# A change to a kernel

A Trainium2 kernel in raw Bass. Each change is traced through the code before it is run; then its result is given, and at the end why.

## The inputs

From the reference program:

~~~python
kernel_name = 'mk_gnn_ffn_d1_gnn_r8_20da40'
~~~

The reference program's inputs, by name, type and shape:

~~~text
x: float32 [1250, 512]
src: int32 [20000]
dst: int32 [20000]
edge_weight1: float32 [20000, 1]
L0_gnn_eps: float32 [4]
L0_gnn_We: float32 [4, 1, 512]
L0_gnn_be: float32 [4, 512]
L0_gnn_W1: float32 [4, 512, 512]
L0_gnn_b1: float32 [4, 512]
L0_gnn_gamma: float32 [4, 512]
L0_gnn_beta: float32 [4, 512]
L0_gnn_W2: float32 [4, 512, 512]
L0_gnn_b2: float32 [4, 512]
L0_ffn_gate_w: float32 [64, 512]
L0_ffn_w1: float32 [64, 512, 256]
L0_ffn_w3: float32 [64, 512, 256]
L0_ffn_w2: float32 [64, 256, 512]
L0_ffn_sw1: float32 [512, 512]
L0_ffn_sw3: float32 [512, 512]
L0_ffn_sw2: float32 [512, 512]
~~~

## The kernel

This version passes the check below. Parts that the changes do not touch are left out, as marked.

~~~python
import concourse.bass as bass
from concourse import mybir
from contextlib import ExitStack
F32, BF16 = mybir.dt.float32, mybir.dt.bfloat16
I32, U32 = mybir.dt.int32, mybir.dt.uint32
ALU = mybir.AluOpType
ACT = mybir.ActivationFunctionType
AX = mybir.AxisListType
P = 128
N, D, E, L = 1250, 512, 20000, 4
NT = -(-N // P)
NP = NT * P
LAST = N - (NT - 1) * P
KC = D // P
EP = 125
EC = E // EP
BN_EPS = LN_EPS = 1e-5
HB = NT // 2
HALF_MAX = (E - 1) // P + 1 + HB - 1
MAIN = [-(-E * HB * P // N // P) + HB // 2 + 1 + 3, -(-E * (N - HB * P) // N // P) + HB // 2 + 3]
MT = sum(MAIN)
RING = 8
assert MT % RING == 0
OVER = [HALF_MAX - m for m in MAIN]
OV0 = [MT + RING, MT + RING + OVER[0]]
COLS = MT + RING + sum(OVER)
B_AT = 1024
ROWS = 160
RROWS = ROWS * NT + 16
NX, KX, HX = 64, 2, 256
CAP = 1024
SCALE = 2.5
XOVER = (N * KX - 1) // P
XT = NX + XOVER
XC = HX // P
WR = 4
REC = 4
class Chain:
    def __init__(self, engine, sem):
        self.engine, self.sem, self.base, self.n = engine, sem, 0, 0
    def __call__(self, instruction):
        self.mark(instruction)
        self.wait()
    def mark(self, instruction):
        instruction.then_inc(self.sem, 1)
        self.n += 1
    def count(self):
        return self.base + self.n
    def wait(self):
        self.engine.wait_ge(self.sem, self.count())
    def enter(self, i, per):
        self.before, self.per = self.base + self.n, per
        self.base, self.n = self.before + i * per, 0
    def leave(self, rounds):
        assert self.n == self.per, (self.n, self.per)
        self.base, self.n = self.before + rounds * self.per, 0
def at_least(engine, sem, value):
    if not isinstance(value, int) or value > 0:
        engine.wait_ge(sem, value)
def build(nc, x, src, dst, ew, eps, We, be, W1, b1, gamma, beta, W2, b2,
          gate_w, xw1, xw3, xw2, sw1, sw3, sw2, out, scratch):
    xb_dram, rec_dram, xn_dram, tok_dram, y_dram = scratch
    with ExitStack() as ctx:
        def sb(name, shape, dt=F32):
            return ctx.enter_context(nc.sbuf_tensor(name, shape, dt))
        def sem(name):
            return ctx.enter_context(nc.semaphore(name))
        def inside(buffer, layout):
            at, views = 0, []
            for parts, dims, dt in layout:
                n = 1
                for d in dims:
                    n *= d
                v = buffer[0:parts, at:at + n]
                at += n
                if dt is not F32:
                    v = v.bitcast(dt)
                if len(dims) > 1:
                    names = "abcd"[:len(dims)]
                    v = v.rearrange(f"p ({' '.join(names)}) -> p {' '.join(names)}", **dict(zip(names, dims)))
                views.append(v)
            return views
        turned = sb("turned", [P, KC * NP])
        hidden_ = sb("hidden_", [P, KC * NP])
        flight = sb("flight", [P, RING * D])
        rows = sb("rows", [P, 3 * D])
# ... lines 87 to 92 left out
        [xres] = inside(turned, [(P, (NT, D), F32)])
        [w3s] = inside(mixed, [(P, (KC, D), F32)])
        [cmpx] = inside(rows, [(P, (XOVER, NX), F32)])
        srcE, dstE, ewE, buckI, buckE, slotF, slotT, slotI, recE, memb, cumu = inside(
            turned, [(EP, (EC,), t) for t in (I32, I32, F32, I32, F32, F32, F32, U32)]
            + [(EP, (EC, REC), F32), (EP, (NT, EC), F32), (EP, (NT, EC), F32)])
        vrow, brow, rrow, tmpc, padrec, vrow0 = inside(
            hidden_, [(P, (COLS,), F32)] * 4 + [(P, (P, REC), F32), (1, (COLS,), F32)])
        lg, both, run, pos, slotm, oh0 = inside(
            flight, [(P, (NT, NX), F32), (P, (NT, NX), F32), (P, (NT + 1, NX), F32)] + [(P, (NT, NX), F32)] * 3)
        oh = [oh0, sb("oh1", [P, NT, NX])]
        xeT, sg, hh, hT, ysb = inside(
            hidden_, [(P, (2, KC, P), F32), (P, (2, HX), F32), (P, (2, HX), F32), (P, (2, XC, P), F32), (P, (WR, D), F32)])
        ident = sb("ident", [P, P])
        below = sb("below", [P, P])
        ones = sb("ones", [P, P])
        zeros_h = sb("zeros_h", [P, D], BF16)
        lane = sb("lane", [P, P])
        vrows = sb("vrows", [3 * L * KC, P])
        vecs = sb("vecs", [P, 3, L, KC])
        zrow = sb("zrow", [P, EC])
        rowtot = sb("rowtot", [EP, NT])
        prior = sb("prior", [EP, NT])
        cnt = sb("cnt", [P, NT])
        cntI = sb("cntI", [P, NT], I32)
        tiles = sb("tiles", [P, NT])
        TS = sb("TS", [P, NT])
        Dd = sb("Dd", [P, NT + 1])
        DD = sb("DD", [P, NT])
        bankI = sb("bankI", [P, COLS], I32)
        NCH = -(-COLS // P)
        rowsel = sb("rowsel", [P, NCH], U32)
        idxT = sb("idxT", [P, COLS], U32)
        wT = sb("wT", [P, COLS])
        dloc = sb("dloc", [P, COLS])
        rec4 = sb("rec4", [EP, 4, REC])
# ... lines 129 to 152 left out
        flagI = sb("flagI", [1, 2], I32)
# ... lines 154 to 171 left out
        tokid = sb("tokid", [P, NT], I32)
# ... lines 173 to 185 left out
        ps = ctx.enter_context(nc.psum_tensor("ps", [P, 8, D], F32))
        s_idle = sem("idle")
        s_const = sem("constants")
        s_zro = sem("zero_bf16")
        s_ldx = sem("x_loaded")
        s_lde = sem("edges_loaded")
        s_padm = sem("pad_records_made")
        s_padw = sem("pad_records_stored")
        s_slot = sem("slots_known")
        s_rot = sem("row_totals_known")
        s_cntp = sem("counts_summed")
        s_rowp = sem("row_numbers_known")
        s_rowt = sem("row_numbers_turned")
        s_rsel = sem("row_numbers_ready")
        s_c4 = sem("pool_copies")
        s_scat = sem("records_scattered")
        s_rowg = sem("record_rows_gathered")
        s_plane = sem("record_planes_turned")
        s_tab = sem("tile_tables_ready")
# ... lines 205 to 212 left out
        s_ldv = sem("vectors_loaded")
# ... lines 214 to 253 left out
        s_scx = sem("tokens_scattered")
# ... lines 255 to 287 left out
        s_fin = sem("final_sum")
        def hold(engine, s, value):
            engine.wait_ge(s, value)
            engine.sem_inc(s_idle, 1)
        def halves(l):
            return [(h, sum(MAIN[:h]), MAIN[h] // RING, MAIN[h] % RING) for h in range(2)]
        block = ctx.enter_context(nc.Block())
        @block.sync
        def _(sp):
            xr = x[0:(NT - 1) * P, :].rearrange("(t p) d -> p t d", p=P)
            sp.dma_start(dstE[:, :], dst.rearrange("(p c) -> p c", p=EP)).then_inc(s_lde, 16)
            sp.dma_start(srcE[:, :], src.rearrange("(p c) -> p c", p=EP)).then_inc(s_lde, 16)
            sp.dma_start(ewE[:, :], ew.rearrange("(p c) o -> p (c o)", p=EP)).then_inc(s_lde, 16)
            for v, a in enumerate((b1, gamma, beta)):
                sp.dma_start(vrows[v * L * KC:(v + 1) * L * KC, :], a.rearrange("l (c p) -> (l c) p", p=P)).then_inc(s_ldv, 16)
            sp.wait_ge(s_const, 1)
            sp.dma_start(hin[:, 0:NT - 1, :], xr).then_inc(s_ldx, 16)
            sp.dma_start(hin[0:LAST, NT - 1, :], x[(NT - 1) * P:N, :]).then_inc(s_ldx, 16)
            sp.dma_start(epsb[:, :], eps.partition_broadcast(P)).then_inc(s_ldx, 16)
            sp.wait_ge(s_padm, 1)
            full = RROWS // P
            sp.dma_start(rec_dram[0:full * P, :].rearrange("(r p) c -> p r c", p=P),
                         padrec[:, :, :].rearrange("p a b -> p (a b)").unsqueeze(1).broadcast_to([P, full, P * REC])
                         ).then_inc(s_padw, 16)
            sp.dma_start(rec_dram[full * P:RROWS, :],
                         padrec[0:RROWS - full * P, :, :].rearrange("p a b -> p (a b)")).then_inc(s_padw, 16)
            sp.dma_start(gw[:, :], gate_w).then_inc(s_gw, 16)
            sp.wait_ge(s_ztab, 1)
            sp.dma_start(tok_dram.rearrange("(p j) o -> p (j o)", p=P), ztab[:, :]).then_inc(s_ztw, 16)
            def load_expert(e, k, done):
                sp.dma_start(w13[:, k, :, 0, :], xw1[bass.ds(e, 1), :, :].rearrange("o (p k) n -> (o p) k n", k=KC)).then_inc(done, 16)
                sp.dma_start(w13[:, k, :, 1, :], xw3[bass.ds(e, 1), :, :].rearrange("o (p k) n -> (o p) k n", k=KC)).then_inc(done, 16)
                sp.dma_start(w2e[:, k, :, :], xw2[bass.ds(e, 1), :, :].rearrange("o (p k) n -> (o p) k n", k=XC)).then_inc(done, 16)
            sp.wait_ge(s_zro, 1)
            sp.dma_start(y_dram[NX * P:XT * P, :].rearrange("(p t) (a c) -> p (t a) c", p=P, a=2),
                         zeros_h[:, :].bitcast(F32).unsqueeze(1).broadcast_to([P, XOVER * 2, D // 2])).then_inc(s_yz, 16)
            for e in range(WR):
                load_expert(e, e, s_w[e])
# ... lines 326 to 352 left out
            def store_y(j, k):
                at_least(sp, s_yc, j + 1)
                sp.dma_start(y_dram[bass.ds(j * P, P), :], ysb[:, k, :]).then_inc(s_ys[k], 16)
            def expert_traffic(j, k):
                sp.wait_ge(s_g2, j - WR + 1)
                load_expert(j, k, s_w[k])
                if not isinstance(j, int) or j > WR:
                    store_y(j - WR - 1, (k - 1) % WR)
# ... lines 361 to 371 left out
                def traffic(o):
                    at_least(sp, s_va, o * 3)
                    e = sp.value_load(eovI[0:1, bass.ds(o, 1)], min_val=0, max_val=NX - 1)
                    load_expert(e, 0, s_vw)
                    sp.wait_ge(s_va, o * 3 + 3)
                    sp.dma_start(y_dram[bass.ds((o + NX) * P, P), :], ysb[:, 0, :]).then_inc(s_vs, 16)
# ... lines 378 to 384 left out
            sp.wait_ge(s_out, 16 * NT)
        @block.gpsimd
        def _(pool):
            nc.gpsimd.memset(hin[:, NT - 1, :], 0.0).then_inc(s_const, 1)
            nc.gpsimd.memset(padrec[:, :, :], 0.0).then_inc(s_c4, 1)
            pool.wait_ge(s_c4, 1)
            nc.gpsimd.memset(padrec[:, :, 1], 65536.0).then_inc(s_padm, 1)
            nc.gpsimd.memset(ones[:, :], 1.0).then_inc(s_c4, 1)
            nc.gpsimd.memset(ident[:, :], 0.0).then_inc(s_c4, 1)
            pool.wait_ge(s_c4, 3)
            nc.gpsimd.affine_select(out=below[:, :], in_=ones[:, :], compare_op=ALU.is_gt, fill=0.0, base=0,
                                    pattern=[[1, P]], channel_multiplier=-1).then_inc(s_const, 1)
            nc.gpsimd.affine_select(out=ident[:, :], in_=ident[:, :], compare_op=ALU.not_equal, fill=1.0, base=0,
                                    pattern=[[-1, P]], channel_multiplier=1).then_inc(s_const, 1)
            nc.gpsimd.iota(lane[:, :], [[1, P]], base=0, channel_multiplier=0,
                           allow_small_or_imprecise_dtypes=True).then_inc(s_const, 1)
            for a, n, v in ((0, MAIN[0], 0), (MAIN[0], MAIN[1], B_AT), (MT, RING, 0),
                            (OV0[0], OVER[0], MAIN[0]), (OV0[1], OVER[1], B_AT + MAIN[1])):
                nc.gpsimd.iota(vrow[:, a:a + n], [[1, n]], base=v, channel_multiplier=0,
                               allow_small_or_imprecise_dtypes=True).then_inc(s_const, 1)
            nc.gpsimd.affine_select(out=valid[:, :], in_=ones[:, 0:1], compare_op=ALU.is_gt, fill=0.0, base=LAST,
                                    pattern=[[0, 1]], channel_multiplier=-1).then_inc(s_const, 1)
            nc.gpsimd.iota(tokid[:, :], [[P, NT]], base=0, channel_multiplier=1).then_inc(s_const, 1)
            pool.wait_ge(s_slot, 1)
            pool.wait_ge(s_padw, 32)
            recs = rec_dram.rearrange("r (e c) -> (r e) c", c=REC)
            def scatter(i):
                nc.gpsimd.tensor_copy(rec4[:, :, :], recE[:, bass.ds(i * 4, 4), :]).then_inc(s_c4, 1)
                nc.gpsimd.tensor_copy(idx4[:, :], slotI[:, bass.ds(i * 4, 4)]).then_inc(s_c4, 1)
                hold(pool, s_c4, i * 2 + 5)
                for k in range(4):
                    pool.indirect_dma_start(recs, bass.IndirectOffsetOnAxis(ap=idx4[:, k:k + 1], axis=0),
                                            rec4[:, k, :], None).then_inc(s_scat, 16)
            scatter(0)
            with pool.Fori(1, EC // 4) as i:
                hold(pool, s_scat, 64 * i)
                scatter(i)
            pool.wait_ge(s_rsel, NCH)
            pool.wait_ge(s_scat, 64 * (EC // 4))
            for c in range(NCH):
                n = min(P, COLS - c * P)
                pool.indirect_dma_start(ring[0:n, c, :], None, rec_dram,
                                        bass.IndirectOffsetOnAxis(ap=rowsel[0:n, c:c + 1], axis=0)).then_inc(s_rowg, 16)
            pool.wait_ge(s_tab, 1)
            needed = [pool.value_load(flagI[0:1, h:h + 1], min_val=0, max_val=HALF_MAX) for h in range(2)]
            with pool.Fori(0, L) as l:
                hold(pool, s_st, (l + 1) * NT * 16)
                def gather(t, k):
                    hold(pool, s_free, l * MT + t + 1)
                    pool.indirect_dma_start(ring[:, k, :], None, xb_dram,
                                            bass.IndirectOffsetOnAxis(ap=cur[:, k:k + 1], axis=0)).then_inc(s_g[k], 16)
                for h, first, groups, rest in halves(l):
# ... lines 437 to 441 left out
                    with pool.If(needed[h] > MAIN[h]):
                        with pool.Fori(0, OVER[h]) as o:
                            hold(pool, s_ou[h], l * OVER[h] + o + 1)
                            nc.gpsimd.tensor_copy(ovi[:, :], idxT[:, bass.ds(o + OV0[h], 1)]).then_inc(s_oi[h], 1)
                            hold(pool, s_oi[h], l * OVER[h] + o + 1)
                            pool.indirect_dma_start(ovx[:, :], None, xb_dram,
                                                    bass.IndirectOffsetOnAxis(ap=ovi[:, :], axis=0)).then_inc(s_og[h], 16)
            pool.wait_ge(s_ztw, 16)
            pool.wait_ge(s_tabx, 1)
            for k in range(KX):
                for t in range(NT):
                    n = min(P, N - t * P)
                    pool.indirect_dma_start(tok_dram, bass.IndirectOffsetOnAxis(ap=tabx[0:n, k, t:t + 1], axis=0),
                                            tokid[0:n, t:t + 1], None).then_inc(s_scx, 16)
            pool.wait_ge(s_tok, 16)
            pool.wait_ge(s_xnw, 16 * NT)
            def tokens(g):
                if not isinstance(g, int):
                    hold(pool, s_tx, g * WR)
                nc.gpsimd.tensor_copy(icur[:, :], tokT[:, bass.ds(g * WR, WR)]).then_inc(s_ic, 1)
                hold(pool, s_ic, g + 1)
                for k in range(WR):
                    pool.indirect_dma_start(xe[:, k, :], None, xn_dram,
                                            bass.IndirectOffsetOnAxis(ap=icur[:, k:k + 1], axis=0)).then_inc(s_xg[k], 16)
# ... lines 466 to 472 left out
                def over_tokens(o):
                    if not isinstance(o, int):
                        hold(pool, s_vp, o * 4)
                    nc.gpsimd.tensor_copy(icur[:, 0:1], tokT[:, bass.ds(o + NX, 1)]).then_inc(s_vi, 1)
                    hold(pool, s_vi, o + 1)
                    pool.indirect_dma_start(xe[:, 0, :], None, xn_dram,
                                            bass.IndirectOffsetOnAxis(ap=icur[:, 0:1], axis=0)).then_inc(s_vg, 16)
# ... lines 480 to 492 left out
        @block.scalar
        def _(act):
            chain = Chain(act, s_act)
            act.wait_ge(s_ln, 1)
            nc.scalar.activation(t1[:, :], t0[:, :], ACT.Sqrt).then_inc(s_lnq, 1)
            act.wait_ge(s_tab, 3)
            nc.scalar.copy(cur[:, :], idxT[:, 0:RING]).then_inc(s_first, 1)
            act.wait_ge(s_first, 1)
            act.sem_inc(s_free, RING)
            needed = [act.value_load(flagI[0:1, h:h + 1], min_val=0, max_val=HALF_MAX) for h in range(2)]
            with act.Fori(0, L) as l:
                def message(t, k):
                    act.wait_ge(s_y, (l * MT + t + 1) * 2)
                    nc.scalar.activation(ring[:, k, :], ring[:, k, :], ACT.Relu).then_inc(s_m, 1)
                    nc.scalar.copy(cur[:, k:k + 1], idxT[:, bass.ds(t + RING, 1)]).then_inc(s_m, 1)
                use = 0
                for h, first, groups, rest in halves(l):
# ... lines 510 to 555 left out
            def turned(j, k):
                act.wait_ge(s_tx, j + 1)
                at_least(act, s_g1, j - 1)
                nc.scalar.copy(xeT[:, k % 2, :, :].rearrange("p k n -> p (k n)"), ps[:, k % 2, :]).then_inc(s_xt, 1)
            def sigmoid(j, k):
                act.wait_ge(s_g1, j + 1)
                at_least(act, s_hh, j - 1)
                nc.scalar.activation(sg[:, k % 2, :], ps[:, 2 + k % 2, 0:HX], ACT.Sigmoid).then_inc(s_sig, 1)
            def result(j, k, turn):
                act.wait_ge(s_g2, j + 1)
                at_least(act, s_ys[k], turn * 16)
                nc.scalar.copy(ysb[:, k, :], ps[:, 6 + k % 2, :]).then_inc(s_yc, 1)
            def step(g, k):
                j = g * WR + k
                static = isinstance(j, int)
                if not static or j < NX:
                    sigmoid(j, k)
                if not static or j + 1 < NX:
                    turned(j + 1, (k + 1) % WR)
                if not static or j >= 2:
                    result(j - 2, (k - 2) % WR, g + (k - 2) // WR)
# ... lines 577 to 588 left out
                def over_act(o):
                    act.wait_ge(s_vp, o * 4 + 1)
                    nc.scalar.copy(xeT[:, 0, :, :].rearrange("p k n -> p (k n)"), ps[:, 0, :]).then_inc(s_va, 1)
                    act.wait_ge(s_vp, o * 4 + 2)
                    nc.scalar.activation(sg[:, 0, :], ps[:, 2, 0:HX], ACT.Sigmoid).then_inc(s_va, 1)
                    act.wait_ge(s_vp, o * 4 + 4)
                    at_least(act, s_vs, o * 16)
                    nc.scalar.copy(ysb[:, 0, :], ps[:, 6, :]).then_inc(s_va, 1)
# ... lines 597 to 600 left out
        def _(dve):
            chain = Chain(dve, s_dve)
            V = nc.vector
            def rsqrt_step():
                chain(V.reciprocal(t1[:, :], t1[:, :]))
                chain(V.tensor_tensor(t2[:, :], t1[:, :], t1[:, :], ALU.mult))
                chain(V.tensor_tensor(t2[:, :], t2[:, :], t0[:, :], ALU.mult))
                chain(V.tensor_scalar(t2[:, :], t2[:, :], -0.5, 1.5, ALU.mult, ALU.add))
                chain(V.tensor_tensor(t1[:, :], t1[:, :], t2[:, :], ALU.mult))
            V.memset(zeros_h[:, :], 0.0).then_inc(s_zro, 1)
            V.memset(ztab[:, :], 0).then_inc(s_ztab, 1)
            chain(V.memset(zrow[:, :], 0.0))
            dve.wait_ge(s_lde, 48)
            chain.mark(V.memset(recE[:, :, 3], 0.0))
            chain.mark(V.tensor_copy(recE[:, :, 0], srcE[:, :]))
            chain.mark(V.tensor_copy(recE[:, :, 1], dstE[:, :]))
            chain.mark(V.tensor_copy(recE[:, :, 2], ewE[:, :]))
            chain(V.tensor_scalar(buckI[:, :], dstE[:, :], 7, None, ALU.arith_shift_right))
            chain(V.tensor_copy(buckE[:, :], buckI[:, :]))
            for b in range(NT):
                chain(V.tensor_scalar(memb[:, b, :], buckE[:, :], float(b), None, ALU.is_equal))
                chain(V.tensor_tensor_scan(cumu[:, b, :], memb[:, b, :], zrow[0:EP, :], 0.0, ALU.add, ALU.add))
            V.tensor_copy(rowtot[:, :], cumu[:, :, EC - 1]).then_inc(s_rot, 1)
            dve.wait_ge(s_cntp, 2)
            chain(V.tensor_copy(prior[:, :], ps[0:EP, 0, 0:NT]))
            chain(V.tensor_copy(cnt[:, :], ps[:, 1, 0:NT]))
            for b in range(NT):
                chain(V.tensor_scalar(slotT[:, :], cumu[:, b, :], prior[:, b:b + 1], float(b * ROWS * P - 1), ALU.add, ALU.add))
                chain(V.tensor_tensor(slotT[:, :], slotT[:, :], memb[:, b, :], ALU.mult))
                if b == 0:
                    chain(V.tensor_copy(slotF[:, :], slotT[:, :]))
                else:
                    chain(V.tensor_tensor(slotF[:, :], slotF[:, :], slotT[:, :], ALU.add))
            V.tensor_copy(slotI[:, :], slotF[:, :]).then_inc(s_slot, 1)
            chain(V.tensor_scalar(tiles[:, :], cnt[:, :], float(P - 1), None, ALU.add))
            chain(V.tensor_copy(cntI[:, :], tiles[:, :]))
            chain(V.tensor_scalar(cntI[:, :], cntI[:, :], 7, None, ALU.arith_shift_right))
            chain(V.tensor_copy(tiles[:, :], cntI[:, :]))
            for h in range(2):
                s = slice(h * HB, (h + 1) * HB)
                chain(V.tensor_tensor_scan(TS[:, s], tiles[:, s], zrow[:, 0:HB], float(h * B_AT), ALU.add, ALU.add))
            chain(V.tensor_scalar(flagI[0:1, 0:1], TS[0:1, HB - 1:HB], 0.0, None, ALU.add))
            chain(V.tensor_scalar(flagI[0:1, 1:2], TS[0:1, NT - 1:NT], float(-B_AT), None, ALU.add))
            chain(V.tensor_tensor(TS[:, :], TS[:, :], tiles[:, :], ALU.subtract))
            chain(V.memset(Dd[:, 0:1], 0.0))
            dve.wait_ge(s_const, 9)
            chain(V.scalar_tensor_tensor(Dd[:, 1:NT + 1], lane[:, 0:NT], float(ROWS), TS[:, :], ALU.mult, ALU.subtract))
            chain(V.tensor_tensor(DD[:, :], Dd[:, 1:NT + 1], Dd[:, 0:NT], ALU.subtract))
            chain(V.tensor_scalar(brow[:, :], vrow[:, :], 0.0, -1.0, ALU.mult, ALU.add))
            chain(V.tensor_copy(rrow[:, :], vrow[:, :]))
            for b in range(NT):
                chain(V.scalar_tensor_tensor(brow[:, :], vrow[:, :], TS[:, b:b + 1], brow[:, :], ALU.is_ge, ALU.add))
                chain(V.tensor_scalar(tmpc[:, :], vrow[:, :], TS[:, b:b + 1], DD[:, b:b + 1], ALU.is_ge, ALU.mult))
                chain(V.tensor_tensor(rrow[:, :], rrow[:, :], tmpc[:, :], ALU.add))
            V.tensor_copy(vrow0[:, :], rrow[0:1, :]).then_inc(s_rowp, 1)
            dve.wait_ge(s_rowt, 1)
            for c in range(NCH):
                n = min(P, COLS - c * P)
                V.tensor_copy(rowsel[0:n, c:c + 1], ps[0:n, 2, c:c + 1]).then_inc(s_rsel, 1)
            chain(V.tensor_scalar(tmpc[:, :], vrow[:, :], float(B_AT), float(-HB), ALU.is_ge, ALU.mult))
            chain(V.tensor_tensor(tmpc[:, :], tmpc[:, :], brow[:, :], ALU.add))
            V.tensor_copy(bankI[:, :], tmpc[:, :]).then_inc(s_tab, 1)
            dve.wait_ge(s_ldx, 48)
            for t in range(NT):
                chain(V.bn_stats(st[:, t, :], hin[:, t, :]))
                chain(V.bn_aggr(mv[:, t, :], st[:, t, :]))
            V.tensor_scalar(t0[:, :], mv[:, :, 1], LN_EPS, None, ALU.add).then_inc(s_ln, 1)
            dve.wait_ge(s_lnq, 1)
            rsqrt_step()
            for t in range(NT):
                chain(V.tensor_scalar(xs[:, t, :], hin[:, t, :], mv[:, t, 0:1], t1[:, t:t + 1], ALU.subtract, ALU.mult))
            chain(V.tensor_scalar(epsb[:, :], epsb[:, :], 1.0, None, ALU.add))
            dve.wait_ge(s_plane, 1)
            V.tensor_copy(idxT[:, :], ps[:, 0, 0:COLS]).then_inc(s_tab, 1)
            chain(V.tensor_copy(wT[:, :], ps[:, 2, 0:COLS]))
            V.scalar_tensor_tensor(dloc[:, :], brow[:, :], float(-P), ps[:, 1, 0:COLS], ALU.mult, ALU.add).then_inc(s_tab, 1)
            dve.wait_ge(s_tab, 3)
            dve.wait_ge(s_vt, 1)
            chain(V.tensor_copy(vecs[:, :, :, :].rearrange("p v l c -> p (v l c)"), ps[:, 7, 0:3 * L * KC]))
# ... lines 680 to 692 left out
                def edges(t, k, turn):
                    dve.wait_ge(s_g[k], (l * (MT // RING) + turn + 1) * 16)
                    V.tensor_scalar(oneh[:, k, :], lane[:, :], dloc[:, bass.ds(t, 1)], None, ALU.is_equal).then_inc(s_y, 1)
                    V.scalar_tensor_tensor(ring[:, k, :], web[:, :], wT[:, bass.ds(t, 1)], ring[:, k, :],
                                           ALU.mult, ALU.add).then_inc(s_y, 1)
# ... lines 698 to 779 left out
            def shared(u):
                q, c = divmod(u, KC)
                v = h1T[:, c, q * 320:(q + 1) * 320]
                dve.wait_ge(s_ssg, u + 1)
                chain(V.tensor_tensor(v, shsig[:, u % 2, :], ps[:, 4 + u % 2 * 2, 0:320], ALU.mult))
                V.tensor_tensor(v, v, ps[:, 5 + u % 2 * 2, 0:320], ALU.mult).then_inc(s_shh, 1)
# ... lines 786 to 835 left out
            def hidden(j, k):
                dve.wait_ge(s_sig, j + 1)
                at_least(dve, s_th, j - 1)
                V.tensor_tensor(hh[:, k % 2, :], sg[:, k % 2, :], ps[:, 2 + k % 2, 0:HX], ALU.mult).then_inc(s_hm, 1)
                dve.wait_ge(s_hm, j + 1)
                V.tensor_tensor(hh[:, k % 2, :], hh[:, k % 2, :], ps[:, 2 + k % 2, HX:2 * HX], ALU.mult).then_inc(s_hh, 1)
            def hidden_turned(j, k):
                dve.wait_ge(s_th, j + 1)
                at_least(dve, s_g2, j - 1)
                hold(dve, s_th, j + 1)
                V.tensor_copy(hT[:, k % 2, :, :].rearrange("p k n -> p (k n)"), ps[:, 4 + k % 2, 0:XC * P]).then_inc(s_ht, 1)
            def step(g, k):
                j = g * WR + k
                static = isinstance(j, int)
                if not static or j < NX:
                    hidden(j, k)
                if not static or 1 <= j <= NX:
                    hidden_turned(j - 1, (k - 1) % WR)
# ... lines 854 to 869 left out
            for u in range(KX * NT):
# ... lines 871 to 875 left out
                last = V.scalar_tensor_tensor(xs[0:n, t, :], ring[0:n, u % RING, :], gate[0:n, k, t:t + 1], xs[0:n, t, :],
                                              ALU.mult, ALU.add)
                last.then_inc(s_fa2, 1)
                if k:
                    dve.wait_ge(s_fa2, u + 1)
                    dve.sem_inc(s_fa, 1)
        @block.tensor
        def _(pe):
            T = nc.tensor
            pe.wait_ge(s_rot, 1)
            pe.wait_ge(s_const, 4)
            T.matmul(ps[0:EP, 0, 0:NT], below[0:EP, 0:EP], rowtot[:, :], start=True, stop=True).then_inc(s_cntp, 1)
            T.matmul(ps[:, 1, 0:NT], ones[0:EP, :], rowtot[:, :], start=True, stop=True).then_inc(s_cntp, 1)
            pe.wait_ge(s_rowp, 1)
            for c in range(NCH):
                n = min(P, COLS - c * P)
                last = T.matmul(ps[0:n, 2, c:c + 1], vrow0[0:1, c * P:c * P + n], ones[0:1, 0:1], start=True, stop=True)
            last.then_inc(s_rowt, 1)
            pe.wait_ge(s_rowg, 16 * NCH)
            pe.wait_ge(s_rsel, NCH)
            for f in range(3):
                for c in range(NCH):
                    n = min(P, COLS - c * P)
                    last = T.transpose(ps[:, f, c * P:c * P + n], ring[0:n, c, :].rearrange("p (e f) -> p f e", f=REC)[:, f, :],
                                       ident[0:n, 0:n])
            last.then_inc(s_plane, 1)
            pe.wait_ge(s_ldv, 48)
            T.transpose(ps[:, 7, 0:3 * L * KC], vrows[:, :], ident[0:3 * L * KC, 0:3 * L * KC]).then_inc(s_vt, 1)
            pe.wait_ge(s_gw, 16)
            for k in range(KC):
# ... lines 906 to 913 left out
                def clear(h):
                    for b in range(HB):
                        if h == 1:
                            pe.wait_ge(s_hin, 1 + l * NT + b + 1)
                        T.matmul(ps[:, b, :], zeros_h[:, 0:P], zeros_h[:, :], start=True, stop=False, skip_group_check=True)
                def add(t, k):
                    bank = pe.value_load(bankI[0:1, bass.ds(t, 1)], min_val=0, max_val=HB - 1)
                    pe.wait_ge(s_m, (l * MT + t + 1) * 2)
                    T.matmul(ps[:, bass.ds(bank, 1), :], oneh[:, k, :], ring[:, k, :], start=False, stop=False,
                             skip_group_check=True).then_inc(s_free, 1)
                use = 0
                def freed(u):
                    if u < 3:
                        pe.wait_ge(s_rd, 10 + (l * NT) + (u - 3 + 1 + 0) + 0)
                    elif u - 3 < 26:
                        pe.wait_ge(s_ra, l * 26 + u - 3 + 1)
                    else:
                        pe.wait_ge(s_rd, 10 + l * NT + u - 3 - 26 + 1)
# ... lines 932 to 987 left out
            def shared_up(u):
                q, c = divmod(u, KC)
                at_least(pe, s_shh, u - 1)
                for v, w in ((4, w1s), (5, w3s)):
                    for k in range(KC):
                        last = T.matmul(ps[:, v + u % 2 * 2, 0:320], w[:, k, c * P:(c + 1) * P], hinT[:, k, q * 320:(q + 1) * 320],
                                        start=k == 0, stop=k == KC - 1)
                last.then_inc(s_sp, 1)
# ... lines 996 to 1012 left out
            def turn_x(k):
                for c in range(KC):
                    last = T.transpose(ps[:, k % 2, c * P:(c + 1) * P],
                                       xe[:, k, :].rearrange("p (d k) -> p k d", k=KC)[:, c, :], ident[:, :])
                return last
            def up(k):
                for c in range(KC):
                    last = T.matmul(ps[:, 2 + k % 2, :], xeT[:, k % 2, c, :], w13[:, k, c, :, :].rearrange("p a n -> p (a n)"),
                                    start=c == 0, stop=c == KC - 1)
                return last
            def turn_h(k):
                for c in range(XC):
                    last = T.transpose(ps[:, 4 + k % 2, c * P:(c + 1) * P],
                                       hh[:, k % 2, :].rearrange("p (d k) -> p k d", k=XC)[:, c, :], ident[:, :])
                return last
            def down(k):
                for c in range(XC):
                    last = T.matmul(ps[:, 6 + k % 2, :], hT[:, k % 2, c, :], w2e[:, k, c, :], start=c == 0, stop=c == XC - 1)
                return last
            def turned(j, k, turn):
                pe.wait_ge(s_xg[k], (turn + 1) * 16)
                at_least(pe, s_xt, j - 1)
                turn_x(k).then_inc(s_tx, 1)
# ... lines 1036 to 1074 left out
CH_LAYER = 16 + 4 + 7
_INS = ["x", "src", "dst", "edge_weight1", "L0_gnn_eps", "L0_gnn_We", "L0_gnn_be", "L0_gnn_W1", "L0_gnn_b1",
        "L0_gnn_gamma", "L0_gnn_beta", "L0_gnn_W2", "L0_gnn_b2", "L0_ffn_gate_w", "L0_ffn_w1", "L0_ffn_w3",
        "L0_ffn_w2", "L0_ffn_sw1", "L0_ffn_sw3", "L0_ffn_sw2"]
def kernel(**inputs):
# ... lines 1080 to 1084 left out
    for name in _INS:
        a = np.ascontiguousarray(inputs[name])
        arrays[f"in_{name}"] = a
        args.append(nc.dram_tensor(f"in_{name}", a.shape, mybir.dt.from_np(a.dtype), kind="ExternalInput").ap())
    out = nc.dram_tensor("out", (N, D), F32, kind="ExternalOutput").ap()
    scratch = [nc.dram_tensor("x_rows", (NP, D), F32).ap(), nc.dram_tensor("records", (RROWS, P * REC), F32).ap(),
               nc.dram_tensor("token_rows", (NP, D), F32).ap(), nc.dram_tensor("token_table", (P * XT, 1), I32).ap(),
               nc.dram_tensor("expert_rows", (XT * P, D), F32).ap()]
# ... lines 1093 to 1095 left out
~~~

## The check

Each version is built for the chip and then run in the instruction-level simulator with its race detector on. The run must end, and the outputs must be finite and agree with the reference within bounds. A version can fail by a data race, a semaphore race, a deadlock, NaN or inf, wrong values, a read of memory that it has not written, or a refusal by the build. The simulator fills memory that was never written with NaN and refuses most reads of bytes that still belong to an earlier tile. The race detector takes semaphore waits and drains, with what follows from them, as order. Queue order serves between TensorE's matmuls and transposes, except in the row-tile case below; on another engine it does not order a compute instruction's write after an earlier compute instruction's read, whatever the distance. It also counts as data races, when nothing orders them, two engines on one PSUM bank and 32-partition quadrant, reads included; two matmuls from different row tiles of one tiling mode into one bank and quadrant; and two Pool instructions in which different Q7 cores both read or both write the same 16 partitions, the cores being counted from each operand's start partition. A wait on an engine's compute instruction covers its earlier compute instructions. Most reads of SBUF or PSUM bytes last written under another tensor's name are refused, padding included.

## Change 1, to the kernel above

~~~diff
--- before.py
+++ after.py
@@ -25,8 +25,11 @@
 OV0 = [MT + RING, MT + RING + OVER[0]]
 COLS = MT + RING + sum(OVER)
 B_AT = 1024
-ROWS = 160
-RROWS = ROWS * NT + 16
+FULL = -(-E // P)
+RROWS = FULL + 1
+PADP = 32
+PADS = RROWS * P - E
+assert PADS % PADP == 0
 NX, KX, HX = 64, 2, 256
 CAP = 1024
 SCALE = 2.5
@@ -93,11 +96,12 @@
         [xres] = inside(turned, [(P, (NT, D), F32)])
         [w3s] = inside(mixed, [(P, (KC, D), F32)])
         [cmpx] = inside(rows, [(P, (XOVER, NX), F32)])
-        srcE, dstE, ewE, buckI, buckE, slotF, slotT, slotI, recE, memb, cumu = inside(
-            turned, [(EP, (EC,), t) for t in (I32, I32, F32, I32, F32, F32, F32, U32)]
-            + [(EP, (EC, REC), F32), (EP, (NT, EC), F32), (EP, (NT, EC), F32)])
-        vrow, brow, rrow, tmpc, padrec, vrow0 = inside(
-            hidden_, [(P, (COLS,), F32)] * 4 + [(P, (P, REC), F32), (1, (COLS,), F32)])
+        srcE, ewE, slotF, slotT, slotI, recE, memb, cumu = inside(
+            turned, [(EP, (EC,), t) for t in (I32, F32, F32, F32, U32)]
+            + [(EP, (EC, REC), F32), (EP, (NT + 1, EC), F32), (EP, (NT, EC), F32)])
+        vrow, brow, tmpc, padrec = inside(
+            hidden_, [(P, (COLS,), F32)] * 3 + [(PADP, (PADS // PADP, REC), F32)])
+        dstE, buckI, buckE = inside(rows, [(EP, (EC + 1,), t) for t in (I32, I32, F32)])
         lg, both, run, pos, slotm, oh0 = inside(
             flight, [(P, (NT, NX), F32), (P, (NT, NX), F32), (P, (NT + 1, NX), F32)] + [(P, (NT, NX), F32)] * 3)
         oh = [oh0, sb("oh1", [P, NT, NX])]
@@ -111,10 +115,14 @@
         vrows = sb("vrows", [3 * L * KC, P])
         vecs = sb("vecs", [P, 3, L, KC])
         zrow = sb("zrow", [P, EC])
-        rowtot = sb("rowtot", [EP, NT])
+        rowtot = sb("rowtot", [EP, NT + 1])
         prior = sb("prior", [EP, NT])
-        cnt = sb("cnt", [P, NT])
-        cntI = sb("cntI", [P, NT], I32)
+        cnt = sb("cnt", [P, NT + 1])
+        upto = sb("upto", [P, NT])
+        start = sb("start", [P, NT])
+        rowI = sb("rowI", [P, 2, NT], I32)
+        row01 = sb("row01", [P, 2, NT])
+        unsI = sb("unsI", [1, 1], I32)
         tiles = sb("tiles", [P, NT])
         TS = sb("TS", [P, NT])
         Dd = sb("Dd", [P, NT + 1])
@@ -122,6 +130,10 @@
         bankI = sb("bankI", [P, COLS], I32)
         NCH = -(-COLS // P)
         rowsel = sb("rowsel", [P, NCH], U32)
+        colid = sb("colid", [P, NCH])
+        vcol = sb("vcol", [P, NCH])
+        tcol = sb("tcol", [P, NCH])
+        ccol = sb("ccol", [P, NCH, NT])
         idxT = sb("idxT", [P, COLS], U32)
         wT = sb("wT", [P, COLS])
         dloc = sb("dloc", [P, COLS])
@@ -186,18 +198,22 @@
         ps = ctx.enter_context(nc.psum_tensor("ps", [P, 8, D], F32))
         s_idle = sem("idle")
         s_const = sem("constants")
+        s_colid = sem("column_numbers")
         s_zro = sem("zero_bf16")
         s_ldx = sem("x_loaded")
+        s_ldd = sem("destinations_loaded")
         s_lde = sem("edges_loaded")
         s_padm = sem("pad_records_made")
-        s_padw = sem("pad_records_stored")
+        s_rec = sem("records_made")
+        s_recw = sem("records_stored")
         s_slot = sem("slots_known")
         s_rot = sem("row_totals_known")
         s_cntp = sem("counts_summed")
-        s_rowp = sem("row_numbers_known")
-        s_rowt = sem("row_numbers_turned")
+        s_uns = sem("order_known")
         s_rsel = sem("row_numbers_ready")
+        s_pc = sem("pool_constants")
         s_c4 = sem("pool_copies")
+        s_gen = sem("dve_slots_chain")
         s_scat = sem("records_scattered")
         s_rowg = sem("record_rows_gathered")
         s_plane = sem("record_planes_turned")
@@ -295,22 +311,25 @@
         @block.sync
         def _(sp):
             xr = x[0:(NT - 1) * P, :].rearrange("(t p) d -> p t d", p=P)
-            sp.dma_start(dstE[:, :], dst.rearrange("(p c) -> p c", p=EP)).then_inc(s_lde, 16)
+            sp.dma_start(dstE[:, 0:EC], dst.rearrange("(p c) -> p c", p=EP)).then_inc(s_ldd, 16)
+            sp.wait_ge(s_const, 1)
+            sp.dma_start(dstE[0:EP - 1, EC:EC + 1], dst.rearrange("(p c) -> p c", p=EP)[1:EP, 0:1],
+                         allow_slow_non_contiguous=True).then_inc(s_ldd, 16)
             sp.dma_start(srcE[:, :], src.rearrange("(p c) -> p c", p=EP)).then_inc(s_lde, 16)
             sp.dma_start(ewE[:, :], ew.rearrange("(p c) o -> p (c o)", p=EP)).then_inc(s_lde, 16)
-            for v, a in enumerate((b1, gamma, beta)):
-                sp.dma_start(vrows[v * L * KC:(v + 1) * L * KC, :], a.rearrange("l (c p) -> (l c) p", p=P)).then_inc(s_ldv, 16)
-            sp.wait_ge(s_const, 1)
+            sp.wait_ge(s_const, 2)
             sp.dma_start(hin[:, 0:NT - 1, :], xr).then_inc(s_ldx, 16)
             sp.dma_start(hin[0:LAST, NT - 1, :], x[(NT - 1) * P:N, :]).then_inc(s_ldx, 16)
             sp.dma_start(epsb[:, :], eps.partition_broadcast(P)).then_inc(s_ldx, 16)
+            flat = rec_dram.rearrange("r c -> (r c)")
             sp.wait_ge(s_padm, 1)
-            full = RROWS // P
-            sp.dma_start(rec_dram[0:full * P, :].rearrange("(r p) c -> p r c", p=P),
-                         padrec[:, :, :].rearrange("p a b -> p (a b)").unsqueeze(1).broadcast_to([P, full, P * REC])
-                         ).then_inc(s_padw, 16)
-            sp.dma_start(rec_dram[full * P:RROWS, :],
-                         padrec[0:RROWS - full * P, :, :].rearrange("p a b -> p (a b)")).then_inc(s_padw, 16)
+            sp.dma_start(flat[E * REC:RROWS * P * REC].rearrange("(p c) -> p c", p=PADP),
+                         padrec[:, :, :].rearrange("p a b -> p (a b)")).then_inc(s_recw, 16)
+            sp.wait_ge(s_rec, 4)
+            sp.dma_start(flat[0:E * REC].rearrange("(p c) -> p c", p=EP),
+                         recE[:, :, :].rearrange("p a b -> p (a b)")).then_inc(s_recw, 16)
+            for v, a in enumerate((b1, gamma, beta)):
+                sp.dma_start(vrows[v * L * KC:(v + 1) * L * KC, :], a.rearrange("l (c p) -> (l c) p", p=P)).then_inc(s_ldv, 16)
             sp.dma_start(gw[:, :], gate_w).then_inc(s_gw, 16)
             sp.wait_ge(s_ztab, 1)
             sp.dma_start(tok_dram.rearrange("(p j) o -> p (j o)", p=P), ztab[:, :]).then_inc(s_ztw, 16)
@@ -385,13 +404,16 @@
             sp.wait_ge(s_out, 16 * NT)
         @block.gpsimd
         def _(pool):
+            nc.gpsimd.memset(dstE[:, EC:EC + 1], 1 << 20).then_inc(s_const, 1)
             nc.gpsimd.memset(hin[:, NT - 1, :], 0.0).then_inc(s_const, 1)
-            nc.gpsimd.memset(padrec[:, :, :], 0.0).then_inc(s_c4, 1)
-            pool.wait_ge(s_c4, 1)
+            nc.gpsimd.memset(padrec[:, :, :], 0.0).then_inc(s_pc, 1)
+            nc.gpsimd.memset(recE[:, :, 3], 0.0).then_inc(s_rec, 1)
+            nc.gpsimd.memset(ones[:, :], 1.0).then_inc(s_pc, 1)
+            nc.gpsimd.memset(ident[:, :], 0.0).then_inc(s_pc, 1)
+            pool.wait_ge(s_pc, 3)
             nc.gpsimd.memset(padrec[:, :, 1], 65536.0).then_inc(s_padm, 1)
-            nc.gpsimd.memset(ones[:, :], 1.0).then_inc(s_c4, 1)
-            nc.gpsimd.memset(ident[:, :], 0.0).then_inc(s_c4, 1)
-            pool.wait_ge(s_c4, 3)
+            nc.gpsimd.iota(colid[:, :], [[P, NCH]], base=0, channel_multiplier=1,
+                           allow_small_or_imprecise_dtypes=True).then_inc(s_colid, 1)
             nc.gpsimd.affine_select(out=below[:, :], in_=ones[:, :], compare_op=ALU.is_gt, fill=0.0, base=0,
                                     pattern=[[1, P]], channel_multiplier=-1).then_inc(s_const, 1)
             nc.gpsimd.affine_select(out=ident[:, :], in_=ident[:, :], compare_op=ALU.not_equal, fill=1.0, base=0,
@@ -405,22 +427,25 @@
             nc.gpsimd.affine_select(out=valid[:, :], in_=ones[:, 0:1], compare_op=ALU.is_gt, fill=0.0, base=LAST,
                                     pattern=[[0, 1]], channel_multiplier=-1).then_inc(s_const, 1)
             nc.gpsimd.iota(tokid[:, :], [[P, NT]], base=0, channel_multiplier=1).then_inc(s_const, 1)
-            pool.wait_ge(s_slot, 1)
-            pool.wait_ge(s_padw, 32)
+            pool.wait_ge(s_uns, 1)
+            pool.wait_ge(s_recw, 32)
             recs = rec_dram.rearrange("r (e c) -> (r e) c", c=REC)
+            unsorted = pool.value_load(unsI[0:1, 0:1], min_val=0, max_val=E)
             def scatter(i):
                 nc.gpsimd.tensor_copy(rec4[:, :, :], recE[:, bass.ds(i * 4, 4), :]).then_inc(s_c4, 1)
                 nc.gpsimd.tensor_copy(idx4[:, :], slotI[:, bass.ds(i * 4, 4)]).then_inc(s_c4, 1)
-                hold(pool, s_c4, i * 2 + 5)
+                hold(pool, s_c4, i * 2 + 2)
                 for k in range(4):
                     pool.indirect_dma_start(recs, bass.IndirectOffsetOnAxis(ap=idx4[:, k:k + 1], axis=0),
                                             rec4[:, k, :], None).then_inc(s_scat, 16)
-            scatter(0)
-            with pool.Fori(1, EC // 4) as i:
-                hold(pool, s_scat, 64 * i)
-                scatter(i)
-            pool.wait_ge(s_rsel, NCH)
-            pool.wait_ge(s_scat, 64 * (EC // 4))
+            with pool.If(unsorted > 0):
+                pool.wait_ge(s_slot, 1)
+                scatter(0)
+                with pool.Fori(1, EC // 4) as i:
+                    hold(pool, s_scat, 64 * i)
+                    scatter(i)
+                pool.wait_ge(s_scat, 64 * (EC // 4))
+            pool.wait_ge(s_rsel, 1)
             for c in range(NCH):
                 n = min(P, COLS - c * P)
                 pool.indirect_dma_start(ring[0:n, c, :], None, rec_dram,
@@ -493,6 +518,11 @@
         @block.scalar
         def _(act):
             chain = Chain(act, s_act)
+            act.wait_ge(s_ldd, 32)
+            nc.scalar.copy(recE[:, :, 1], dstE[:, 0:EC]).then_inc(s_rec, 1)
+            act.wait_ge(s_lde, 32)
+            nc.scalar.copy(recE[:, :, 0], srcE[:, :]).then_inc(s_rec, 1)
+            nc.scalar.copy(recE[:, :, 2], ewE[:, :]).then_inc(s_rec, 1)
             act.wait_ge(s_ln, 1)
             nc.scalar.activation(t1[:, :], t0[:, :], ACT.Sqrt).then_inc(s_lnq, 1)
             act.wait_ge(s_tab, 3)
@@ -610,56 +640,59 @@
             V.memset(zeros_h[:, :], 0.0).then_inc(s_zro, 1)
             V.memset(ztab[:, :], 0).then_inc(s_ztab, 1)
             chain(V.memset(zrow[:, :], 0.0))
-            dve.wait_ge(s_lde, 48)
-            chain.mark(V.memset(recE[:, :, 3], 0.0))
-            chain.mark(V.tensor_copy(recE[:, :, 0], srcE[:, :]))
-            chain.mark(V.tensor_copy(recE[:, :, 1], dstE[:, :]))
-            chain.mark(V.tensor_copy(recE[:, :, 2], ewE[:, :]))
+            dve.wait_ge(s_colid, 1)
+            chain(V.tensor_copy(vcol[:, :], colid[:, :]))
+            shift = 0
+            for a, v in ((MAIN[0], B_AT), (MT, 0), (OV0[0], MAIN[0]), (OV0[1], B_AT + MAIN[1])):
+                chain(V.tensor_scalar(tcol[:, :], colid[:, :], float(a), float(v - a - shift), ALU.is_ge, ALU.mult))
+                chain(V.tensor_tensor(vcol[:, :], vcol[:, :], tcol[:, :], ALU.add))
+                shift = v - a
+            dve.wait_ge(s_ldd, 32)
             chain(V.tensor_scalar(buckI[:, :], dstE[:, :], 7, None, ALU.arith_shift_right))
             chain(V.tensor_copy(buckE[:, :], buckI[:, :]))
             for b in range(NT):
-                chain(V.tensor_scalar(memb[:, b, :], buckE[:, :], float(b), None, ALU.is_equal))
-                chain(V.tensor_tensor_scan(cumu[:, b, :], memb[:, b, :], zrow[0:EP, :], 0.0, ALU.add, ALU.add))
-            V.tensor_copy(rowtot[:, :], cumu[:, :, EC - 1]).then_inc(s_rot, 1)
+                chain.mark(V.tensor_scalar(memb[:, b, :], buckE[:, 0:EC], float(b), None, ALU.is_equal))
+            chain(V.tensor_tensor(memb[:, NT, :], buckE[:, 0:EC], buckE[:, 1:EC + 1], ALU.is_gt))
+            V.tensor_reduce(rowtot[:, :], memb[:, :, :], AX.X, ALU.add).then_inc(s_rot, 1)
             dve.wait_ge(s_cntp, 2)
-            chain(V.tensor_copy(prior[:, :], ps[0:EP, 0, 0:NT]))
-            chain(V.tensor_copy(cnt[:, :], ps[:, 1, 0:NT]))
-            for b in range(NT):
-                chain(V.tensor_scalar(slotT[:, :], cumu[:, b, :], prior[:, b:b + 1], float(b * ROWS * P - 1), ALU.add, ALU.add))
-                chain(V.tensor_tensor(slotT[:, :], slotT[:, :], memb[:, b, :], ALU.mult))
-                if b == 0:
-                    chain(V.tensor_copy(slotF[:, :], slotT[:, :]))
-                else:
-                    chain(V.tensor_tensor(slotF[:, :], slotF[:, :], slotT[:, :], ALU.add))
-            V.tensor_copy(slotI[:, :], slotF[:, :]).then_inc(s_slot, 1)
-            chain(V.tensor_scalar(tiles[:, :], cnt[:, :], float(P - 1), None, ALU.add))
-            chain(V.tensor_copy(cntI[:, :], tiles[:, :]))
-            chain(V.tensor_scalar(cntI[:, :], cntI[:, :], 7, None, ALU.arith_shift_right))
-            chain(V.tensor_copy(tiles[:, :], cntI[:, :]))
+            chain(V.tensor_copy(cnt[:, :], ps[:, 1, 0:NT + 1]))
+            V.tensor_copy(unsI[:, :], cnt[0:1, NT:NT + 1]).then_inc(s_uns, 1)
+            chain(V.tensor_tensor_scan(upto[:, :], cnt[:, 0:NT], zrow[:, 0:NT], 0.0, ALU.add, ALU.add))
+            chain(V.tensor_tensor(start[:, :], upto[:, :], cnt[:, 0:NT], ALU.subtract))
+            chain.mark(V.tensor_copy(rowI[:, 0, :], start[:, :]))
+            chain(V.tensor_scalar(rowI[:, 1, :], upto[:, :], -1.0, None, ALU.add))
+            chain(V.tensor_scalar(rowI[:, :, :], rowI[:, :, :], 7, None, ALU.arith_shift_right))
+            chain(V.tensor_copy(row01[:, :, :], rowI[:, :, :]))
+            chain(V.scalar_tensor_tensor(tiles[:, :], row01[:, 1, :], 1.0, row01[:, 0, :], ALU.add, ALU.subtract))
             for h in range(2):
                 s = slice(h * HB, (h + 1) * HB)
                 chain(V.tensor_tensor_scan(TS[:, s], tiles[:, s], zrow[:, 0:HB], float(h * B_AT), ALU.add, ALU.add))
-            chain(V.tensor_scalar(flagI[0:1, 0:1], TS[0:1, HB - 1:HB], 0.0, None, ALU.add))
+            chain.mark(V.tensor_scalar(flagI[0:1, 0:1], TS[0:1, HB - 1:HB], 0.0, None, ALU.add))
             chain(V.tensor_scalar(flagI[0:1, 1:2], TS[0:1, NT - 1:NT], float(-B_AT), None, ALU.add))
+            chain.mark(V.memset(Dd[:, 0:1], 0.0))
             chain(V.tensor_tensor(TS[:, :], TS[:, :], tiles[:, :], ALU.subtract))
-            chain(V.memset(Dd[:, 0:1], 0.0))
-            dve.wait_ge(s_const, 9)
-            chain(V.scalar_tensor_tensor(Dd[:, 1:NT + 1], lane[:, 0:NT], float(ROWS), TS[:, :], ALU.mult, ALU.subtract))
+            chain(V.tensor_tensor(Dd[:, 1:NT + 1], row01[:, 0, :], TS[:, :], ALU.subtract))
             chain(V.tensor_tensor(DD[:, :], Dd[:, 1:NT + 1], Dd[:, 0:NT], ALU.subtract))
-            chain(V.tensor_scalar(brow[:, :], vrow[:, :], 0.0, -1.0, ALU.mult, ALU.add))
-            chain(V.tensor_copy(rrow[:, :], vrow[:, :]))
-            for b in range(NT):
-                chain(V.scalar_tensor_tensor(brow[:, :], vrow[:, :], TS[:, b:b + 1], brow[:, :], ALU.is_ge, ALU.add))
-                chain(V.tensor_scalar(tmpc[:, :], vrow[:, :], TS[:, b:b + 1], DD[:, b:b + 1], ALU.is_ge, ALU.mult))
-                chain(V.tensor_tensor(rrow[:, :], rrow[:, :], tmpc[:, :], ALU.add))
-            V.tensor_copy(vrow0[:, :], rrow[0:1, :]).then_inc(s_rowp, 1)
-            dve.wait_ge(s_rowt, 1)
-            for c in range(NCH):
-                n = min(P, COLS - c * P)
-                V.tensor_copy(rowsel[0:n, c:c + 1], ps[0:n, 2, c:c + 1]).then_inc(s_rsel, 1)
-            chain(V.tensor_scalar(tmpc[:, :], vrow[:, :], float(B_AT), float(-HB), ALU.is_ge, ALU.mult))
-            chain(V.tensor_tensor(tmpc[:, :], tmpc[:, :], brow[:, :], ALU.add))
-            V.tensor_copy(bankI[:, :], tmpc[:, :]).then_inc(s_tab, 1)
+            cols = [P, NCH, NT]
+            chain(V.tensor_tensor(ccol[:, :, :], vcol[:, :].unsqueeze(2).broadcast_to(cols),
+                                  TS[:, :].unsqueeze(1).broadcast_to(cols), ALU.is_ge))
+            chain(V.tensor_tensor(ccol[:, :, :], ccol[:, :, :], DD[:, :].unsqueeze(1).broadcast_to(cols), ALU.mult))
+            chain(V.tensor_reduce(tcol[:, :], ccol[:, :, :], AX.X, ALU.add))
+            chain(V.tensor_tensor(tcol[:, :], tcol[:, :], vcol[:, :], ALU.add))
+            V.tensor_scalar(rowsel[:, :], tcol[:, :], float(FULL), None, ALU.min).then_inc(s_rsel, 1)
+            unsorted = dve.value_load(unsI[0:1, 0:1], min_val=0, max_val=E)
+            with dve.If(unsorted > 0):
+                slots = Chain(dve, s_gen)
+                slots(V.tensor_tensor(prior[:, :], ps[0:EP, 0, 0:NT], start[0:EP, :], ALU.add))
+                for b in range(NT):
+                    slots(V.tensor_tensor_scan(cumu[:, b, :], memb[:, b, :], zrow[0:EP, :], 0.0, ALU.add, ALU.add))
+                    slots(V.tensor_scalar(slotT[:, :], cumu[:, b, :], prior[:, b:b + 1], -1.0, ALU.add, ALU.add))
+                    slots(V.tensor_tensor(slotT[:, :], slotT[:, :], memb[:, b, :], ALU.mult))
+                    if b == 0:
+                        slots(V.tensor_copy(slotF[:, :], slotT[:, :]))
+                    else:
+                        slots(V.tensor_tensor(slotF[:, :], slotF[:, :], slotT[:, :], ALU.add))
+                V.tensor_copy(slotI[:, :], slotF[:, :]).then_inc(s_slot, 1)
             dve.wait_ge(s_ldx, 48)
             for t in range(NT):
                 chain(V.bn_stats(st[:, t, :], hin[:, t, :]))
@@ -670,6 +703,13 @@
             for t in range(NT):
                 chain(V.tensor_scalar(xs[:, t, :], hin[:, t, :], mv[:, t, 0:1], t1[:, t:t + 1], ALU.subtract, ALU.mult))
             chain(V.tensor_scalar(epsb[:, :], epsb[:, :], 1.0, None, ALU.add))
+            dve.wait_ge(s_const, 11)
+            chain(V.tensor_scalar(brow[:, :], vrow[:, :], 0.0, -1.0, ALU.mult, ALU.add))
+            for b in range(NT):
+                chain(V.scalar_tensor_tensor(brow[:, :], vrow[:, :], TS[:, b:b + 1], brow[:, :], ALU.is_ge, ALU.add))
+            chain(V.tensor_scalar(tmpc[:, :], vrow[:, :], float(B_AT), float(-HB), ALU.is_ge, ALU.mult))
+            chain(V.tensor_tensor(tmpc[:, :], tmpc[:, :], brow[:, :], ALU.add))
+            V.tensor_copy(bankI[:, :], tmpc[:, :]).then_inc(s_tab, 1)
             dve.wait_ge(s_plane, 1)
             V.tensor_copy(idxT[:, :], ps[:, 0, 0:COLS]).then_inc(s_tab, 1)
             chain(V.tensor_copy(wT[:, :], ps[:, 2, 0:COLS]))
@@ -883,16 +923,10 @@
         def _(pe):
             T = nc.tensor
             pe.wait_ge(s_rot, 1)
-            pe.wait_ge(s_const, 4)
-            T.matmul(ps[0:EP, 0, 0:NT], below[0:EP, 0:EP], rowtot[:, :], start=True, stop=True).then_inc(s_cntp, 1)
-            T.matmul(ps[:, 1, 0:NT], ones[0:EP, :], rowtot[:, :], start=True, stop=True).then_inc(s_cntp, 1)
-            pe.wait_ge(s_rowp, 1)
-            for c in range(NCH):
-                n = min(P, COLS - c * P)
-                last = T.matmul(ps[0:n, 2, c:c + 1], vrow0[0:1, c * P:c * P + n], ones[0:1, 0:1], start=True, stop=True)
-            last.then_inc(s_rowt, 1)
+            pe.wait_ge(s_const, 5)
+            T.matmul(ps[0:EP, 0, 0:NT], below[0:EP, 0:EP], rowtot[:, 0:NT], start=True, stop=True).then_inc(s_cntp, 1)
+            T.matmul(ps[:, 1, 0:NT + 1], ones[0:EP, :], rowtot[:, :], start=True, stop=True).then_inc(s_cntp, 1)
             pe.wait_ge(s_rowg, 16 * NCH)
-            pe.wait_ge(s_rsel, NCH)
             for f in range(3):
                 for c in range(NCH):
                     n = min(P, COLS - c * P)
~~~

### Trace

**1. Hunks in order.**
- Constants: ROWS goes. FULL=157, RROWS=158, PADS=224, PADP=32.
- Views: `turned`, `hidden_` and `rows` get new layouts. dstE, buckI and buckE move to `rows`.
- New tensors: upto, start, rowI, row01, unsI, colid, vcol, tcol, ccol. rowtot and cnt grow to NT+1.
- Semaphores: s_ldd, s_rec, s_recw, s_uns, s_pc, s_gen and s_colid come. s_padw, s_rowp and s_rowt go.
- SP: shifted destination column, flat record store and pad store, later vrows loads.
- Pool: dstE tail memset, s_pc, colid, conditional scatter.
- ACT: three record copies.
- DVE: tables over columns, slots under `If`, brow and bankI after the norm.
- PE: NT+1 counts in bank 1, no turned row numbers.

**2. Do the layouts fit?** NT=10, EC=160, MAIN=[86,82], MT=168, OVER=[75,79], OV0=[176,251], COLS=330, NCH=3. `turned`: 5·160+640+1760+1600=4800 of 5120 floats. `hidden_`: 990+28=1018. `rows`: 3·161=483 of 1536. The views are disjoint. The first writers of `rows` after the prologue are in omitted lines; no guess is made.

**3. Is dstE complete before its reads?** Pool memsets column 160 on s_const 1. SP waits for that, then writes partitions 0..123 of that column. Partition 124 keeps 1<<20, bucket 8192, so the last comparison is false. DVE and ACT wait `s_ldd, 32`, the sum of both DMAs, and SP had seen the memset. Closed.

**4. Can s_rec be met by the wrong increments?** One comes from Pool and three from ACT; SP waits for 4, which is all of them. ACT copies destinations after s_ldd 32, and sources and weights after s_lde 32. The four record planes are different bytes. The store writes 125·640=80000 elements; the pad store writes 80000..80896, which is 32·28. s_recw 32 is likewise the full total of both. The second padrec memset follows `pool.wait_ge(s_pc, 3)`. Closed.

**5. Shifted s_const numbers.** The order is dstE 1, hin 2, below 3, ident 4, lane 5, vrow 6..10, valid 11, tokid 12. SP waits 2 for hin. PE waits 5, and ones precedes below through the s_pc wait. DVE waits 11 before the first vrow read. All increments come unconditionally from Pool. Closed for these readers.

**6. vcol.** The added steps are 938, −1106, +78 and +945. Column 0 gives 0, column 86 gives 1024, 168 gives 0, 176 gives 86, 251 gives 1106. They match the five iotas. Columns 330..383 are finite and unused: the last chunk takes n=74. Closed.

**7. Row arithmetic.** Start goes to row start>>7, the end to (upto−1)>>7, and tiles is their difference plus one. An empty bucket at 256 gives 1−2+1=0; an empty one at 5 gives 1 harmless tile. Dd is start row minus TS, and DD telescopes from Dd[0]=0. Half 0 beyond its end reads later rows, whose destinations minus 512 are at least 128, so the one-hot is zero. Half 1 beyond its end is clipped at 157, the pad row. Row 156 holds 32 edges and 96 pads with destination 65536. A row shared by two buckets is added in each through its own dloc, so no edge counts twice. Half 0 with 80 full rows plus boundary tiles fits near 85 of 86; any excess has the overflow columns. The values agree.

**8. DVE order.** `chain.mark` on ten memb writes is followed by the chained comparison, whose wait covers them before tensor_reduce. The two rowI writes are covered by the second's wait. Marked flagI and Dd writes are covered by the next chain. unsI is written before several chained waits, so DVE's value_load is safe; Pool waits s_uns. Arguments in the form `AX.X, ALU.add` cannot be compared with a printed call. Broadcast inputs are SBUF and start at partition 0.

**9. PSUM.** PE writes banks 0 and 1; DVE reads cnt after s_cntp 2. Later transposes in banks 0..2 wait s_rowg, which needs Pool's s_rsel wait, after cnt was read. On the unsorted path DVE reads bank 0 for prior and then raises s_slot, which Pool waits for before the gathers. No bank collision. Removing PE's s_rsel wait is covered by the same chain.

**10. Conditional path.** Both engines test the same unsI, so s_slot is raised exactly when it is awaited. s_c4 starts at 0, scatter(0) waits 2, scatter(1) waits 4, scatter(39) waits 80. s_scat ends at 2560. Scatter follows s_recw 32, so the DRAM overwrite is ordered. s_gen is used only inside the branch, leaving s_dve counts intact. No deadlock.

**11. What did the old scatter's waits also cover?** Its s_c4 wait covered lane, valid and tokid, being later Pool instructions. With sorted destinations the branch is skipped. Valid and lane are covered by DVE's 11. Tokid is number 12: Pool's `indirect_dma_start(tok_dram, ..., tokid...)` reads it after s_tabx, s_ztw and the whole layer loop. No printed wait names 12. Between them Pool issues many DMAs whose completion returns through s_g, s_m and s_free, and it performs value_load on its own queue. Whether these count as covering the iota depends on whether a Pool-issued DMA counts as a later Pool instruction. The Trainium skill says only that consecutive Pool instructions are no barrier between Q7 cores; here the read is far away. On an actual schedule the data is present, but the detector's view stays open. Lines 437–441 are omitted. This remains the one real risk.

**12. Reuse of the moved buffers.** padrec and recE DMAs finish before s_recw, which precedes the gathers and s_plane. hidden_ tables now live until dloc as before. SP's vrows load is waited for by PE with 48. No cycle appears: up to that load SP needs only Pool and ACT work that itself waits on DMAs already issued.

**13. Forecast.** Rows, counts and branches agree, and the new stores are ordered by full-total waits. The riskiest new access is the conditional scatter with the gathers behind it, closed by `pool.wait_ge(s_recw, 32)`, `pool.wait_ge(s_slot, 1)`, `pool.wait_ge(s_scat, 64 * (EC // 4))` and `pool.wait_ge(s_rsel, 1)`. The thin tokid ordering would be a data race if the detector finds no cover. A pass is somewhat likelier.

Verdict before the run: it passes the check (chance of passing: 60 in 100).

### Result

The version failed with a data race.

~~~text
RaceCondition: Single-core race (core 0)
READ(tokid) without proper synchronization with prior op WRITE(tokid) which is Pool instruction #23, but this READ is only synchronized with Pool instructions through #22. The current op is SDMA packets on SWDGE queue 0 (qPoolDynamic) engines 0,1,2,3,4,5,6,7,8,9,10,11,12,13,14,15 (#675 on engine 0).
Prior Instruction I-442 :  PL Iota out=[dt.int32@tokid_set:[[10, 128], [1, 10]]] pattern=[[128, 10]] base=0 channel_multiplier=1  update:S[constants]++1
Current Instruction I-885 :  PL DMACopy out=[dt.int32@token_table_set:[[1, 10624], [1, 1]]] in=[dt.int32@tokid_set:[[10, 128], [1, 1]], dt.uint32@tabx_set:[[20, 128], [1, 1]], R[Pool_last_index_883]] queue=qPoolDynamic mode=Copy oob_is_err=True cce_op=AluOpType.bypass single_packet=False ant_dge_precooked=False  update:S[tokens_scattered]+=16
~~~

## Why change 1 failed

Another version passed the same check. Against the failing version:

~~~diff
--- before.py
+++ after.py
@@ -471,6 +471,7 @@
                             hold(pool, s_oi[h], l * OVER[h] + o + 1)
                             pool.indirect_dma_start(ovx[:, :], None, xb_dram,
                                                     bass.IndirectOffsetOnAxis(ap=ovi[:, :], axis=0)).then_inc(s_og[h], 16)
+            pool.wait_ge(s_const, 12)
             pool.wait_ge(s_ztw, 16)
             pool.wait_ge(s_tabx, 1)
             for k in range(KX):
~~~

The message names the pair: the Pool iota that writes `tokid` (I-442, Pool #23) and the SWDGE indirect DMA that reads it (I-885). Counting `s_const`, `dstE` is 1, `hin` 2, `below` 3, `ident` 4, `lane` 5, the five `vrow` iotas 6 to 10, `valid` 11 and `tokid` 12. The largest printed wait is DVE's `dve.wait_ge(s_const, 11)`. It covers Pool through `valid`, which fits the message's "through #22".

In the passing kernel, `scatter(0)` always ran. Its two `tensor_copy` instructions follow the iota, and `hold(pool, s_c4, i * 2 + 5)` waits for them, which by the check's rule covers earlier Pool instructions. The change puts scatter under `pool.If(unsorted > 0)`. The message is consistent with that branch being skipped, likely because the destinations are sorted.

The repair's `pool.wait_ge(s_const, 12)` stands before the token scatter and demands the full total, so it is a real cure. The deciding rule comes from the check and the message: order comes from waits and drains, and program order does not order this read after the write. The Trainium skill's GPSIMD page agrees that issuing later Pool instructions does not hold them for earlier ones. The read comes after four layers, so stale data on a chip is improbable, but no page guarantees it (not run).

The trace in hindsight. Step 11 reached the exact place and stated "No printed wait names 12", then left it open as depending on "whether a Pool-issued DMA counts as a later Pool instruction". The check's text does not settle that question in so many words and lines 437 to 441 are omitted, but the message answers it: the read is synchronized with Pool only through #22, so the DMA completions gave no cover. The gathers raise `s_g`, and the DMA copies they count are carried out by SDMA engines; `s_m` is raised by ACT and `s_free` by PE (and once by ACT). None is an increment by a Pool compute instruction after the iota. The Pool copies printed between the two points, in scatter and in the overflow loop, stand under `If`. The GPSIMD page says that completion gates only what waits on the instruction's semaphore, so distance ("here the read is far away") was no order.

Step 5 counted `tokid` as 12 but closed only the listed readers, without asking who waits for 12. Step 13 then called the gap "thin" and still forecast a pass. The layout, column and row arithmetic that the trace recounts holds.

To carry over. When a change puts a block with waits on an engine's own instructions under a condition, list every earlier instruction those waits covered, and for each later access that conflicts with it, a DMA's above all, find a wait or an explicit drain that orders the two when the branch is skipped.
